# A change to a kernel

A Trainium2 kernel in raw Bass for eight cores. Each change is traced through the code before it is run; then its result is given, and at the end why.

## The inputs

From the reference program:

~~~python
kernel_name = 'mk_macaron_d1_jaxref_r8_66164c'
_drawn_inputs = setup_inputs
def setup_inputs(seed: int=0):
    np.random.seed(seed)
    _w = jnp.asarray
    def _L0_attn_setup():
        import jax, jax.numpy as jnp
        import numpy as np
        B, S, E, H, D = (1, 256, 128, 16, 64)
        LAM_INIT = 0.8
        LN_EPS = 1e-05
        key = jax.random.key(seed)
        ks = jax.random.split(key, 6)
        w = 0.02
        return {'X': jax.random.normal(ks[0], (B, S, E), dtype=jnp.float32), 'Wq': jax.random.normal(ks[1], (H, E, 2 * D), dtype=jnp.float32) * w, 'bq': jnp.zeros((H, 2 * D), dtype=jnp.float32), 'Wk': jax.random.normal(ks[2], (H, E, 2 * D), dtype=jnp.float32) * w, 'bk': jnp.zeros((H, 2 * D), dtype=jnp.float32), 'Wv': jax.random.normal(ks[3], (H, E, D), dtype=jnp.float32) * w, 'bv': jnp.zeros((H, D), dtype=jnp.float32), 'Wo': jax.random.normal(ks[4], (H * D, E), dtype=jnp.float32) * w, 'bo': jnp.zeros((E,), dtype=jnp.float32), 'gamma': jnp.ones((E,), dtype=jnp.float32), 'beta': jnp.zeros((E,), dtype=jnp.float32), 'lam': jnp.float32(0.5)}
    _L0_attn_in = _L0_attn_setup()
    def _L0_ffn_setup():
        import jax, jax.numpy as jnp
        import numpy as np
        NUM_EXPERTS = 8
        HIDDEN = 128
        FFN = 512
        BATCH = 2
        SEQ = 256
        key = jax.random.key(seed)
        k_x, k_g, k_u, k_d = jax.random.split(key, 4)
        scale_in = 1.0 / np.sqrt(HIDDEN)
        scale_mid = 1.0 / np.sqrt(FFN)
        return {'hidden_states': jax.random.normal(k_x, (BATCH, SEQ, HIDDEN), dtype=jnp.float32), 'Wg': jax.random.normal(k_g, (NUM_EXPERTS, HIDDEN, FFN), dtype=jnp.float32) * scale_in, 'Wu': jax.random.normal(k_u, (NUM_EXPERTS, HIDDEN, FFN), dtype=jnp.float32) * scale_in, 'Wd': jax.random.normal(k_d, (NUM_EXPERTS, FFN, HIDDEN), dtype=jnp.float32) * scale_mid}
    _L0_ffn_in = _L0_ffn_setup()
    _d = {'L0_attn_X': _L0_attn_in['X'], 'L0_attn_Wq': _L0_attn_in['Wq'], 'L0_attn_bq': _L0_attn_in['bq'], 'L0_attn_Wk': _L0_attn_in['Wk'], 'L0_attn_bk': _L0_attn_in['bk'], 'L0_attn_Wv': _L0_attn_in['Wv'], 'L0_attn_bv': _L0_attn_in['bv'], 'L0_attn_Wo': _L0_attn_in['Wo'], 'L0_attn_bo': _L0_attn_in['bo'], 'L0_attn_gamma': _L0_attn_in['gamma'], 'L0_attn_beta': _L0_attn_in['beta'], 'L0_attn_lam': _L0_attn_in['lam'], 'L0_ffn_Wg': _L0_ffn_in['Wg'], 'L0_ffn_Wu': _L0_ffn_in['Wu'], 'L0_ffn_Wd': _L0_ffn_in['Wd']}
    _x0 = _d['L0_attn_X']
    _d['L0_attn_X'] = jax.random.normal(jax.random.fold_in(jax.random.key(seed), 1), (8, 512, 128), dtype=_x0.dtype)
    del _x0
    return _d
def setup_inputs(seed=0):
    import zlib
    import numpy as np
    out = dict(_drawn_inputs(seed))
    spreads = {'L0_attn_bq': (0.0, 0.8),
     'L0_attn_bk': (0.0, 2.0),
     'L0_attn_bv': (0.0, 0.672),
     'L0_attn_bo': (0.0, 0.27),
     'L0_attn_gamma': (1.0, 0.577),
     'L0_attn_beta': (0.0, 0.605)}
    factors = {'L0_attn_Wq': 8.0, 'L0_attn_Wk': 8.0, 'L0_attn_Wv': 7.524}
    for name, (base, spread) in spreads.items():
        noise = np.random.default_rng([zlib.crc32(name.encode()), seed]).standard_normal(out[name].shape)
        drawn = base * np.exp(spread * noise) if base else spread * noise
        out[name] = jnp.asarray(drawn.astype(out[name].dtype))
    for name, factor in factors.items():
        out[name] = (out[name] * factor).astype(out[name].dtype)
    return out
~~~

## The kernel

This version passes the check below. Parts that the changes do not touch are left out, as marked.

~~~python
from contextlib import ExitStack
import concourse.bass as bass
from concourse import mybir
F32 = mybir.dt.float32
F32R = mybir.dt.float32r
ALU = mybir.AluOpType
ACT = mybir.ActivationFunctionType
AX_X = mybir.AxisListType.X
P = 128
CORES = 8
LN_EPS = 1e-5
FFN_SCALE = 0.5
ATTN_SCALE = 1.0 - 0.8
DMA = 16
def f32(ap):
    return ap.bitcast(F32)
def three_pass(nc, out, w_hi, w_lo, m_hi, m_lo, start, stop, low_ready=None, same_group=False):
    nc.tensor.matmul(out, w_hi, m_hi, start=start, stop=False, skip_group_check=same_group)
    nc.tensor.matmul(out, w_lo, m_hi, start=False, stop=False, skip_group_check=same_group)
    if low_ready is not None:
        nc.tensor.wait_ge(*low_ready)
    return nc.tensor.matmul(out, w_hi, m_lo, start=False, stop=stop, skip_group_check=same_group)
def wait(engine, semaphore, count):
    if count > 0:
        engine.wait_ge(semaphore, count)
# ... lines 26 to 32 left out
    def sem(self, name):
        return self.ctx.enter_context(self.nc.semaphore(name))
# ... lines 35 to 37 left out
def program(nc, m, ctx, X, Wq, bq, Wk, bk, Wv, bv, Wo, bo, gamma, beta, lam, Wg, Wu, Wd, out):
    NE, E, F = Wg.shape
    S = X.shape[1]
    J = S // P
    H, _, D2 = Wq.shape
    D = Wv.shape[2]
    FC = F // P
    NC = NE * FC
    PASSES = 2
    PAIRS = H // 2
    QT = J
    SLOTS = H * QT
    SCORE_SCALE = D ** -0.5
# ... lines 51 to 57 stand in the diff
    HALF = J // HALVES
    HS = HALF * P
    ident = m.sb("ident", [P, P])
    x_a, x_b = m.sb("x_a", [P, J, E]), m.sb("x_b", [P, J, E])
    z, z_hi, z_lo = m.sb("z", [P, J, E]), m.sb("z_hi", [P, S], F32R), m.sb("z_lo", [P, S], F32R)
    bn, mv, rstd = m.sb("bn", [P, J, 6]), m.sb("mv", [P, J, 2]), m.sb("rstd", [P, J])
    var_eps, minus_half = m.sb("var_eps", [P, J]), m.sb("minus_half", [P, J])
    turn_T, y = m.sb("turn_T", [P, S]), m.sb("y", [P, J, E])
    act_warm = m.sb("act_warm", [P, 1])
    raw = [m.sb(f"raw_{n}", [P, RING, F]) for n in "gud"]
    w_hi = [m.sb(f"w{n}_hi", [P, RING, F], F32R) for n in "gud"]
    w_lo = [m.sb(f"w{n}_lo", [P, RING, F], F32R) for n in "gud"]
    wqk_hi, wqk_lo = m.sb("wqk_hi", [P, H, 2 * P], F32R), m.sb("wqk_lo", [P, H, 2 * P], F32R)
    wv_hi, wv_lo = m.sb("wv_hi", [P, H, D], F32R), m.sb("wv_lo", [P, H, D], F32R)
    wo_hi, wo_lo = m.sb("wo_hi", [P, PAIRS, E], F32R), m.sb("wo_lo", [P, PAIRS, E], F32R)
    bq_s, bk_s, bo_s = m.sb("bq_s", [P, H]), m.sb("bk_s", [P, H]), m.sb("bo_s", [P, 1])
    bv_s = m.sb("bv_s", [P, PAIRS])
# ... lines 75 to 77 left out
    gamma_b, beta_b = m.sb("gamma_b", [P, 1, E]), m.sb("beta_b", [P, 1, E])
    q_hi, q_lo = m.sb("q_hi", [P, KB, S], F32R), m.sb("q_lo", [P, KB, S], F32R)
    k_hi, k_lo = m.sb("k_hi", [P, KB, S], F32R), m.sb("k_lo", [P, KB, S], F32R)
    v_sb = m.sb("v_sb", [P, J, H, D])
    neg_max, sums, recips = m.sb("neg_max", [P, E1, 2]), m.sb("sums", [P, E1, 2]), m.sb("recips", [P, E1, 2])
    e1, e2 = m.sb("e1", [P, E1, S]), m.sb("e2", [P, E2, S])
    room = m.sb("room", [P, HB * J * S])
    probs_kq = room[:].rearrange("p (n k q) -> p n k q", n=HB, k=J)
# ... lines 86 to 89 left out
    o_hi, o_lo = m.sb("o_hi", [P, S], F32R), m.sb("o_lo", [P, S], F32R)
    gate, hid = e1[:, 0:2], e1[:, 2:4]
    held = [t[:, n] for t in (k_hi, k_lo, q_hi, q_lo) for n in range(KB)]
    h_hi, h_lo = held[0:NH], held[NH:2 * NH]
    psA = [m.ps(f"psA{i}", [P, 2, S]) for i in range(2)]
    psT, psO, psY, psM = m.ps("psT", [P, J, P]), m.ps("psO", [P, S]), m.ps("psY", [P, S]), m.ps("psM", [P, S])
    psG, psU = [psA[0][:, n] for n in range(2)], [psA[1][:, n] for n in range(2)]
    psD = psY
    psH = [psM[:, 0:HS], psO[:, 0:HS]]
    tiles = [slice(half * HALF, (half + 1) * HALF) for half in range(HALVES)]
    cols = [slice(half * HS, (half + 1) * HS) for half in range(HALVES)]
# ... lines 101 to 104 left out
    w_hi_done, w_first, w_split, w_hi_dve = m.sem("w_hi_done"), m.sem("w_first"), m.sem("w_split"), m.sem("w_hi_dve")
    in_bias, in_rows, rows_turned = m.sem("in_bias"), m.sem("in_rows"), m.sem("rows_turned")
    a_hi_done, a_lo_done, bias_done = m.sem("a_hi_done"), m.sem("a_lo_done"), m.sem("bias_done")
    stats_done, mean_done, var_done, rstd_done = m.sem("stats_done"), m.sem("mean_done"), m.sem("var_done"), m.sem("rstd_done")
    z_done, zT_done, z_hi_done, z_lo_done = m.sem("z_done"), m.sem("zT_done"), m.sem("z_hi_done"), m.sem("z_lo_done")
    g_done, u_done, d_done = m.sem("g_done"), m.sem("u_done"), m.sem("d_done")
    gate_done, hid_done, h_hi_done, h_lo_done = m.sem("gate_done"), m.sem("hid_done"), m.sem("h_hi_done"), m.sem("h_lo_done")
    dT_copied, dT_back, x_done = m.sem("dT_copied"), m.sem("dT_back"), m.sem("x_done")
    m_filled, m_hi, m_read = m.sem("m_filled"), m.sem("m_hi"), m.sem("m_read")
    v_read_act, v_read_dve = m.sem("v_read_act"), m.sem("v_read_dve")
# ... lines 115 to 125 stand in the diff
    A_STEP = {FC * (2 + n // 2) + 1 + n % 2: piece for n, piece in enumerate(A_PIECES)}
    a_in = [m.sem(f"a_in{n}") for n in range(len(A_PIECES))]
    ROW_LOADS, BIASES = 4, 3
    TURN_ROWS, TAKE_ROWS = 12, 14
    FIRST_SPLITS = {0: [(0, 2), (1, 0)], 1: [(1, 1)], 2: [(1, 2)]}
    def piece_of(piece):
        kind, first, end = piece
        at = slice(first, end)
        if kind == "v":
            return raw_v[:, at], wv_hi[:, at], wv_lo[:, at]
        if kind == "o":
            return raw_o[:, at], wo_hi[:, at], wo_lo[:, at]
# ... lines 138 to 146 stand in the diff
        return (u, (0, 1, None, 2)[r]) if c < NC and r != 2 and e > 0 and u < PASSES * NE and (f, c) != (0, NC - 1) else None
    def loads(u):
        return 3 * DMA * (u // RING)
    def lo_count(u):
        return 3 * u
    FIRST = [("k", 0), ("q", 0), ("k", 1), ("q", 1)]
    FIRST_BANK = [psT[:].rearrange("p k q -> p (k q)"), psO[:], psA[1][:, 0], psM[:]]
# ... lines 154 to 160 stand in the diff
    M_HEADS = [use for use in M_ORDER if use[0] != "v"]
    def v_of(bank):
        return bank.rearrange("p (h d) -> p h d", d=D)
    def filled(use):
        return m_filled, M_ORDER.index(use) + 1
    def read(use):
        if use[0] == "v":
            on = on_vector(use)
            return (v_read_dve if on else v_read_act), sum(on_vector(("v", k)) == on for k in range(use[1] + 1))
        return m_read, M_HEADS.index(use) + 1
    V_ON_DVE = (1, 3, 5, 7)
# ... lines 172 to 225 stand in the diff
        def load_use(u):
            s = u % RING
            if u == RING:
                sp.wait_ge(w_first, 3)
            elif u > RING:
                sp.wait_ge(w_split, lo_count(u - RING))
# ... lines 232 to 273 left out
        for half in range(HALVES):
            sp.wait_ge(x_done, HALVES + half + 1)
            sp.dma_start(out_v[:, tiles[half]], x_b[:, tiles[half]]).then_inc(out_done, DMA)
        sp.wait_ge(out_done, HALVES * DMA)
    @block.gpsimd
    def _(pool):
        def norm_scale(norm):
# ... lines 281 to 286 stand in the diff
            else:
                pool.wait_ge(w_hi_done, 3 * (u if u < LATE_U else u - 1) + k + 1)
            nc.gpsimd.tensor_tensor(w_lo[k][:, u % RING], raw[k][:, u % RING], f32(w_hi[k][:, u % RING]),
                                    ALU.subtract).then_inc(w_split, 1)
# ... lines 291 to 296 left out
        def feed_forward(f):
            for c in range(NC):
                if (due := split_due(f, c)) is not None:
                    split_low(*due)
                if f == 0 and c - 1 in A_STEP and A_STEP[c - 1][0] != "q":
                    split_attention(A_PIECES.index(A_STEP[c - 1]), A_STEP[c - 1])
# ... lines 303 to 319 left out
        for norm in NORMS[0:2]:
# ... lines 321 to 324 left out
        for norm in NORMS[2:4]:
            norm_scale(norm)
        for i in range(SLOTS + MIX):
            if (past := slot_due(i, MIX)) is not None:
                mix(past)
            if i == LAST_SPLIT:
# ... lines 331 to 338 stand in the diff
        def norm_stats(norm, part):
            n, at = NORMS.index(norm), tiles[norm[2]]
            if norm[0:2] == ("z", 1):
                dve.wait_ge(x_done, norm[2] + 1)
            if norm[0:2] == ("z", 0):
                dve.wait_ge(x_in[norm[2]], DMA)
            for j in range(J)[at]:
                last = nc.vector.bn_stats(bn[:, j], part(j))
# ... lines 347 to 353 left out
        def norm_z(norm, part):
            dve.wait_ge(rstd_done, NORMS.index(norm) + 1)
            for j in range(J)[tiles[norm[2]]]:
                nc.vector.tensor_scalar(z[:, j], part(j), mv[:, j, 0:1], rstd[:, j:j + 1],
                                        ALU.subtract, ALU.mult).then_inc(z_done, 1)
        def low_z(n, half):
            dve.wait_ge(z_hi_done, HALVES * n + half + 1)
            nc.vector.tensor_tensor(z_lo[:, cols[half]], psH[half], f32(z_hi[:, cols[half]]), ALU.subtract).then_inc(z_lo_done, 1)
# ... lines 362 to 364 left out
        def small_biases():
# ... lines 366 to 374 left out
            nc.vector.tensor_scalar(bv_s[:], psT[:, 0, 2 * H:2 * H + PAIRS], one_minus_lam[:], None, ALU.mult).then_inc(bias_done, 1)
        def split_q(n, piece):
            source, hi, lo = piece_of(piece)
            dve.wait_ge(a_hi_done, n + 1)
            nc.vector.scalar_tensor_tensor(lo, source, SCORE_SCALE, f32(hi), ALU.mult, ALU.subtract).then_inc(a_lo_done, 1)
        def hidden(g):
# ... lines 381 to 390 stand in the diff
                    hidden(NC * f + c)
                if f == 0 and c == 0:
                    low_first(2)
                if c >= 1:
                    low_h(NC * f + c - 1)
                if f == 0 and c == TAKE_ROWS:
# ... lines 397 to 407 stand in the diff
            hi, lo, bias = (q_hi, q_lo, bq_s) if kind == "q" else (k_hi, k_lo, bk_s)
            nc.vector.scalar_tensor_tensor(lo[:, k % KB], psM_, bias[:, k:k + 1], f32(hi[:, k % KB]), ALU.add, ALU.subtract).then_inc(m_read, 1)
        def copy_v(use):
            half, st = divmod(use[1], J)
            dve.wait_ge(*filled(use))
            nc.vector.tensor_copy(v_sb[:, st, half * HV:(half + 1) * HV], v_of(psM[:])).then_inc(v_read_dve, 1)
        def maximum(i):
            for n in range(2):
                dve.wait_ge(scores, 2 * i + n + 1)
                nc.vector.tensor_reduce(neg_max[:, i % E1, n:n + 1], psA[i % 2][:, n], axis=AX_X, op=ALU.max, negate=True).then_inc(max_done, 1)
        def reciprocals(i):
            dve.wait_ge(exp_done, 2 * i + 2)
            nc.vector.reciprocal(recips[:, i % E1], sums[:, i % E1]).then_inc(recip_done, 1)
            if scaled_by_vector(i):
                dve.wait_ge(recip_done, i + 1)
                nc.vector.tensor_scalar(e2[:, i % E2], e2[:, i % E2], recips[:, i % E1, 1:2], minus_lam[:],
                                        ALU.mult, ALU.mult).then_inc(e2_dve, 1)
        def mix(i):
# ... lines 426 to 442 stand in the diff
        def output_stats(half):
            dve.wait_ge(y_turned, half + 1)
            norm_stats(("y", 0, half), turned_y)
        def scale_output(half):
            for j in range(J)[tiles[half]]:
                last = nc.vector.scalar_tensor_tensor(y[:, j], turned_y(j), mv[:, j, 0:1], gamma_b[:, 0], ALU.subtract, ALU.mult)
            last.then_inc(y_scaled, 1)
        def output(half):
            dve.wait_ge(rstd_done, NORMS.index(("y", 0, half)) + 1)
            dve.wait_ge(y_scaled, half + 1)
            for j in range(J)[tiles[half]]:
                last = nc.vector.scalar_tensor_tensor(x_a[:, j], y[:, j], rstd[:, j:j + 1], x_a[:, j], ALU.mult, ALU.add)
            last.then_inc(x2_done, 1)
        def attention():
            for half in range(HALVES):
# ... lines 458 to 473 stand in the diff
                    use = M_AT[i - M_READ]
                    if use[0] != "v":
# ... lines 476 to 507 stand in the diff
            for half in range(HALVES):
                norm_z(("z", n, half), lambda j: x[:, j])
        for half in range(HALVES):
            norm_stats(("z", 0, half), lambda j: x_a[:, j])
        for half in range(HALVES):
            norm_z(("z", 0, half), lambda j: x_a[:, j])
        low_z(0, 0)
        low_first(0)
        low_z(0, 1)
        low_first(1)
# ... lines 518 to 524 stand in the diff
            if u < RING:
# ... lines 526 to 532 stand in the diff
            act.wait_ge(a_in[n], DMA)
            scale = SCORE_SCALE if A_PIECES[n][0] == "q" else 1.0
            nc.scalar.activation(hi, source, ACT.Copy, scale=scale).then_inc(a_hi_done, 1)
        def high_z(n, half):
            act.wait_ge(zT_done, HALVES * n + half + 1)
            nc.scalar.activation(z_hi[:, cols[half]], psH[half], ACT.Copy).then_inc(z_hi_done, 1)
# ... lines 539 to 549 stand in the diff
                    gates(NC * f + c)
                if c >= 1:
                    high_h(NC * f + c - 1)
                if f == 0 and c in FIRST_SPLITS:
                    for u, k in FIRST_SPLITS[c]:
                        split_high(u, k)
                if (due := split_due(f, c)) is not None:
                    split_high(*due)
# ... lines 558 to 565 stand in the diff
            kind, k = use
            act.wait_ge(*filled(use))
            wait(act, scores, 2 * QT * (k - KB + 1))
            hi, bias = (q_hi, bq_s) if kind == "q" else (k_hi, bk_s)
            nc.scalar.activation(hi[:, k % KB], psM_, ACT.Identity, bias=bias[:, k:k + 1]).then_inc(m_hi, 1)
# ... lines 571 to 574 left out
        def exps(i):
            wait(act, probs_T, i - E1 + 1)
            if i >= E2:
                act.wait_ge(*mixed(i - E2))
            for n, e in enumerate((e1[:, i % E1], e2[:, i % E2])):
                act.wait_ge(max_done, 2 * i + n + 1)
                nc.scalar.activation(e, psA[i % 2][:, n], ACT.Exp, bias=neg_max[:, i % E1, n:n + 1],
                                     accum_out=sums[:, i % E1, n:n + 1]).then_inc(exp_done, 1)
        def copy_p(i):
            h, qt = ORDER[i]
            wait(act, pv_done, (h - HB) // 2 + 1)
            act.wait_ge(probs_T, i + 1)
            nc.scalar.activation(probs_kq[:, h % HB, :, qt * P:(qt + 1) * P], bank_t(i), ACT.Copy).then_inc(copied_act, 1)
        def high_o(g):
# ... lines 589 to 621 stand in the diff
        high_z(0, 0)
        split_high(0, 0)
        high_z(0, 1)
        split_high(0, 1)
        feed_forward(0)
        nc.scalar.activation(act_warm[:], ident[:, 0:1], ACT.Exp)
# ... lines 628 to 651 stand in the diff
            pe.wait_ge(z_lo_done, HALVES)
            nc.tensor.matmul(psG[0], chunk(w_hi[0], 0), z_lo[:], start=False, stop=False)
            pe.wait_ge(w_first, 1)
            nc.tensor.matmul(psG[0], chunk(w_lo[0], 0), z_hi[:], start=False, stop=True).then_inc(g_done, 1)
            pe.wait_ge(w_hi_done, 2)
            nc.tensor.matmul(psU[0], chunk(w_hi[1], 0), z_hi[:], start=True, stop=False)
            nc.tensor.matmul(psU[0], chunk(w_hi[1], 0), z_lo[:], start=False, stop=False)
            pe.wait_ge(w_first, 2)
# ... lines 660 to 676 stand in the diff
            for c in range(NC + DOWN):
                g = NC * f + c
                if g == 0:
                    first_gate_up()
                elif c < NC:
                    if c % FC == 0:
                        pe.wait_ge(w_split, lo_count(g // FC) - 1)
# ... lines 684 to 693 left out
        def turn_back(half):
            for j in range(HALF):
                last = nc.tensor.matmul(psH[half][:, j * P:(j + 1) * P], turn_T[:, half * HS + j * P:half * HS + (j + 1) * P], ident[:],
                                        start=True, stop=True, is_transpose=True)
            return last
# ... lines 699 to 709 left out
        def score(i):
# ... lines 711 to 714 left out
            if i == 1:
                pe.wait_ge(*read(FIRST[2]))
            wait(pe, exp_done, 2 * (i - 1))
            for step, (q, k) in enumerate(((q_hi, k_hi), (q_hi, k_lo), (q_lo, k_hi))):
                if qt == 0 and step > 0:
                    pe.wait_ge(*read(("k" if step == 1 else "q", h)))
                for softmax, rows in enumerate((slice(0, D), slice(D, P))):
                    last = nc.tensor.matmul(psA[i % 2][:, softmax], q[rows, n, at], k[rows, n], start=step == 0, stop=step == 2)
# ... lines 723 to 731 stand in the diff
            else:
                wait_copied(i)
            pe.wait_ge(*mixed(i))
            for kt in range(J):
                last = nc.tensor.matmul(bank_t(i)[:, kt], e1[:, i % E1, kt * P:(kt + 1) * P], ident[:], start=True, stop=True, is_transpose=True)
            last.then_inc(probs_T, 1)
        def weigh_v(g, kt):
            if kt == 0:
                wait(pe, o_lo_done, g)
                wait_copied(2 * QT * (g + 1))
            for head in range(2):
                h = 2 * g + head
                last = nc.tensor.matmul(psO[head * D:(head + 1) * D], v_sb[:, kt, h], probs_kq[:, h % HB, kt],
# ... lines 745 to 771 stand in the diff
            pe.wait_ge(z_hi_done, 2 * HALVES)
# ... lines 773 to 783 stand in the diff
                for kt, lag in enumerate(WEIGH):
                    if (g := pair_due(i, lag)) is not None:
# ... lines 786 to 805 stand in the diff
    import numpy as _np
    import concourse.bacc as _bacc
# ... lines 808 to 823 left out
~~~

## The check

Each version is built for the chip and then run in the instruction-level simulator with its race detector on. The run must end, and the outputs must be finite and agree with the reference within bounds. A version can fail by a data race, a semaphore race, a deadlock, NaN or inf, wrong values, a read of memory that it has not written, or a refusal by the build. The simulator fills memory that was never written with NaN and refuses most reads of bytes that still belong to an earlier tile.

## Change 1, to the kernel above

~~~diff
--- before.py
+++ after.py
@@ -51,7 +51,7 @@
     assert D2 == 2 * D == P and E == P and FC == 4 and SCORE_SCALE == 0.125 and H % 4 == 0
     RING = 2
     NH = 5
-    KB, HB = 3, 4
+    KB, HB = 4, 4
     E1, E2 = 5, 4
     HALF_SLOTS = 4
     HALVES = 2
@@ -115,11 +115,11 @@
     scores, max_done, exp_done, recip_done = m.sem("scores"), m.sem("max_done"), m.sem("exp_done"), m.sem("recip_done")
     e1_scaled, e2_dve, e2_pool, probs_dve, probs_pool = (
         m.sem(n) for n in ("e1_scaled", "e2_dve", "e2_pool", "probs_dve", "probs_pool"))
-    probs_T, copied_act, copied_dve = m.sem("probs_T"), m.sem("copied_act"), m.sem("copied_dve")
+    probs_T, copied_act = m.sem("probs_T"), m.sem("copied_act")
     pv_done, o_hi_done, o_lo_done, wo_done = m.sem("pv_done"), m.sem("o_hi_done"), m.sem("o_lo_done"), m.sem("wo_done")
     y_T_done, y_turned, y_scaled, residual_done, x2_done = (
         m.sem(n) for n in ("y_T_done", "y_turned", "y_scaled", "residual_done", "x2_done"))
-    NORMS = [("z", 0, 0), ("z", 0, 1), ("z", 1, 0), ("z", 1, 1), ("y", 0, 0), ("y", 0, 1), ("z", 2, 0), ("z", 2, 1)]
+    NORMS = [("z", 0, 0), ("z", 0, 1), ("z", 1, 0), ("z", 1, 1), ("y", 0, 0), ("z", 2, 0), ("y", 0, 1), ("z", 2, 1)]
     X_v, out_v = X[0].rearrange("(p j) e -> p j e", j=J), out[0].rearrange("(p j) e -> p j e", j=J)
     A_PIECES = [(kind, 4 * n, 4 * n + 4) for n in range(H // 4) for kind in "qk"]
     A_PIECES += [("v", 0, H // 2), ("v", H // 2, H), ("o", 0, PAIRS // 2), ("o", PAIRS // 2, PAIRS)]
@@ -138,9 +138,21 @@
         cols = slice(0, P) if kind == "q" else slice(P, 2 * P)
         return raw_qk[:, at, cols], wqk_hi[:, at, cols], wqk_lo[:, at, cols]
     DOWN = 4
-    IDLE_TURNS = [(26, 4, 4), (22, 3, 7), (45, 2, 7)]
+    IDLE_TURNS = [(26, 4, 4), (22, 3, 7), (10, 0, 4)]
+    HEAD = FC
+    def unit_half(g):
+        return (g - NC) // HEAD if NC <= g < NC + 2 * HEAD else None
+    def unit_cols(g):
+        return slice(0, S) if unit_half(g) is None else cols[unit_half(g)]
+    def room_of(g):
+        return slice(0, S) if unit_half(g) is None else slice(0, HS)
+    def chunk_of(g):
+        return g if g < NC + HEAD else g - HEAD
+    def units(chunks):
+        return chunks if chunks <= NC else chunks + HEAD
     def chunk(w, g):
-        return w[:, g // FC % RING, g % FC * P:(g % FC + 1) * P]
+        c = chunk_of(g)
+        return w[:, c // FC % RING, c % FC * P:(c % FC + 1) * P]
     def split_due(f, c):
         e, r = divmod(c, FC)
         u = NE * f + e + 1
@@ -154,7 +166,7 @@
     HV = H // 2
     M_AT = {2 * n + 1: ("v", n) for n in range(2 * J)}
     for h in range(H - 2):
-        early = {H - 4: (0, 1), H - 3: (-1, 0)}.get(h, (0, 2))
+        early = {H - 4: (0, 1), H - 3: (-2, -1)}.get(h, (0, 2))
         M_AT[h * QT + early[0]] = ("k", h + 2)
         M_AT[h * QT + early[1]] = ("q", h + 2)
     M_ORDER = FIRST + [M_AT[i] for i in sorted(M_AT)]
@@ -172,54 +184,48 @@
     def on_vector(use):
         return use[1] in V_ON_DVE
     MIX, MIX_V, TURN, COPY, M_READ = 1, 3, 4, 5, 1
-    WEIGH = [(13, 13), (15, 13), (17, 14), (19, 14)]
-    O_HIGH, O_LOW, O_PROJECT = (20, 15), (21, 16), (22, 17)
-    LAST = PAIRS - 1
-    ORDER = [(h, qt) for h in range(2 * LAST) for qt in range(QT)] + [(2 * LAST + n, qt) for half in tiles for n in range(2) for qt in range(QT)[half]]
-    TURNED_LAST, COPIED_LAST = SLOTS + 1, SLOTS + 2
-    HALF_AT = (COPIED_LAST, COPIED_LAST + 1)
-    LAST_O_HIGH, LAST_PROJECT, LAST_Y, LAST_TURN = 1, 2, 3, 3
+    WEIGH = [(13, 13), (15, 14), (17, 14), (19, 15)]
+    O_HIGH, O_LOW, O_PROJECT = (20, 16), (21, 17), (22, 18)
+    LAST = PAIRS - 2
+    LATE_HEADS = range(2 * LAST, H)
+    ORDER = [(h, qt) for h in range(2 * LAST) for qt in range(QT)] + [(h, qt) for half in tiles for h in LATE_HEADS for qt in range(QT)[half]]
+    ITEMS = [(g, half) for half in range(HALVES) for g in range(LAST, PAIRS)]
+    ITEM_BANK = [psM, psO, psO, psO]
+    WEIGH_ITEM, HIGH_ITEM, LOW_ITEM, PROJECT_ITEM = {57: (0, 0), 58: (0, 1), 61: (1, 0), 62: (1, 1)}, {59: 0, 63: 1}, {59: 0}, {60: 0}
     SPARE_T = SLOTS - HALF_SLOTS
-    ATTN_STEPS = HALF_AT[1] + LAST_TURN + 1
-    DVE_STEPS = COPIED_LAST + 1
     LATE_U = NE + 1
     LATE_STEP = {20: 0, 24: 1, 28: 2}
     LAST_SPLIT = 10
+    RESIDUAL_STEP = 56
+    EARLY_RECIP = {SLOTS - 2: [SLOTS - 5, SLOTS - 4], SLOTS - 1: [SLOTS - 3]}
     def slot_due(i, lag):
         return i - lag if 0 <= i - lag < SLOTS else None
-    def turned_at(i):
-        return [s for s in range(SLOTS) if min(s + TURN, TURNED_LAST) == i]
-    def copied_at(i):
-        return [s for s in range(SLOTS) if min(s + COPY, COPIED_LAST) == i]
     def pair_due(i, lags):
         for g in range(LAST):
             if i == 2 * QT * g + lags[g == LAST - 1]:
                 return g
         return None
+    def recips_at(i):
+        return EARLY_RECIP.get(i, [i - MIX] if i >= MIX else [])
     def bank_t(i):
         if i >= SPARE_T:
             n, bank = divmod(i - SPARE_T, 2)
             return psA[n][:, bank].rearrange("p (k q) -> p k q", q=P)
         return psT[:]
-    def half_due(i, lag):
-        return HALF_AT.index(i - lag) if i - lag in HALF_AT else None
-    SCALED_V, SCALED_LESS, MIXED_V = (0, 2), (2,), (3,)
-    COPIED_V = (SLOTS - 3, SLOTS - 1)
+    SCALED_V, SCALED_LESS, MIXED_V, MIXED_LAST = (0, 2), (2,), (3,), SLOTS - 2
     def scaled_by_vector(i):
-        return i == SLOTS - 1 or i % QT in SCALED_V and i % (2 * QT) not in SCALED_LESS
-    def copied_by_vector(i):
-        return i in COPIED_V
+        return i % QT in SCALED_V and i % (2 * QT) not in SCALED_LESS
     def mixed_by_vector(i):
-        return i % QT in MIXED_V
-    def count(which, i):
-        return sum(s % QT in which for s in range(i + 1))
+        return i % QT in MIXED_V or i == MIXED_LAST
+    def vector_mixed(i):
+        return sum(mixed_by_vector(s) for s in range(i + 1))
     def pool_mixed(i):
-        return i + 1 - count(MIXED_V, i)
+        return i + 1 - vector_mixed(i)
     def e2_scaled(i):
         by_vector = sum(scaled_by_vector(s) for s in range(i + 1))
         return (e2_dve, by_vector) if scaled_by_vector(i) else (e2_pool, i + 1 - by_vector)
     def mixed(i):
-        return (probs_dve, count(MIXED_V, i)) if mixed_by_vector(i) else (probs_pool, pool_mixed(i))
+        return (probs_dve, vector_mixed(i)) if mixed_by_vector(i) else (probs_pool, pool_mixed(i))
     block = ctx.enter_context(nc.Block())
     @block.sync
     def _(sp):
@@ -281,6 +287,11 @@
             n, at = NORMS.index(norm), tiles[norm[2]]
             pool.wait_ge(var_done, n + 1)
             nc.gpsimd.tensor_tensor(rstd[:, at], var_eps[:, at], minus_half[:, at], ALU.pow).then_inc(rstd_done, 1)
+        def last_z(half):
+            norm_scale(("z", 2, half))
+            pool.wait_ge(rstd_done, NORMS.index(("z", 2, half)) + 1)
+            for j in range(J)[tiles[half]]:
+                nc.gpsimd.tensor_scalar(z[:, j], x_a[:, j], mv[:, j, 0:1], rstd[:, j:j + 1], ALU.subtract, ALU.mult).then_inc(z_done, 1)
         def split_low(u, k):
             if u == LATE_U:
                 pool.wait_ge(w_hi_dve, k + 1)
@@ -331,8 +342,9 @@
                 split_low(NE, 2)
             if i in LATE_STEP:
                 split_low(LATE_U, LATE_STEP[i])
-        for norm in NORMS[4:]:
-            norm_scale(norm)
+        for half in range(HALVES):
+            norm_scale(("y", 0, half))
+            last_z(half)
         feed_forward(1)
     @block.vector
     def _(dve):
@@ -381,10 +393,37 @@
             wait(dve, h_lo_done, g - 1)
             dve.wait_ge(gate_done, g + 1)
             dve.wait_ge(u_done, g + 1)
-            nc.vector.tensor_tensor(hid[:, g % 2], psU[g % 2], gate[:, g % 2], ALU.mult).then_inc(hid_done, 1)
+            at = room_of(g)
+            nc.vector.tensor_tensor(hid[:, g % 2, at], psU[g % 2][:, at], gate[:, g % 2, at], ALU.mult).then_inc(hid_done, 1)
         def low_h(g):
             dve.wait_ge(h_hi_done, g + 1)
-            nc.vector.tensor_tensor(h_lo[g % NH], hid[:, g % 2], f32(h_hi[g % NH]), ALU.subtract).then_inc(h_lo_done, 1)
+            at = room_of(g)
+            nc.vector.tensor_tensor(h_lo[g % NH][:, at], hid[:, g % 2, at], f32(h_hi[g % NH][:, at]), ALU.subtract).then_inc(h_lo_done, 1)
+        def back_to_x(f, x_from, x_to):
+            for half in range(HALVES):
+                at = tiles[half]
+                dve.wait_ge(dT_back, HALVES * f + half + 1)
+                nc.vector.scalar_tensor_tensor(x_to[:, at], psH[half].rearrange("p (j e) -> p j e", e=E), FFN_SCALE, x_from[:, at],
+                                               ALU.mult, ALU.add).then_inc(x_done, 1)
+        def second_feed_forward():
+            low_z(2, 0)
+            output_stats(1)
+            scale_output(1)
+            output(1)
+            dve.wait_ge(x2_done, 2)
+            norm_stats(("z", 2, 1), lambda j: x_a[:, j])
+            for n in range(HEAD):
+                hidden(NC + n)
+                if n >= 1:
+                    low_h(NC + n - 1)
+            low_h(NC + HEAD - 1)
+            low_z(2, 1)
+            for n in range(HEAD, NC + HEAD + 1):
+                if n < NC + HEAD:
+                    hidden(NC + n)
+                if n > HEAD:
+                    low_h(NC + n - 1)
+            back_to_x(1, x_a, x_b)
         def feed_forward(f, x_from, x_to):
             for c in range(NC + 1):
                 if c < NC:
@@ -397,11 +436,7 @@
                     small_biases()
                 if f == 0 and c - 1 in A_STEP and A_STEP[c - 1][0] == "q":
                     split_q(A_PIECES.index(A_STEP[c - 1]), A_STEP[c - 1])
-            for half in range(HALVES):
-                at = tiles[half]
-                dve.wait_ge(dT_back, HALVES * f + half + 1)
-                nc.vector.scalar_tensor_tensor(x_to[:, at], psH[half].rearrange("p (j e) -> p j e", e=E), FFN_SCALE, x_from[:, at],
-                                               ALU.mult, ALU.add).then_inc(x_done, 1)
+            back_to_x(f, x_from, x_to)
         def low_m(use, psM_=psM[:]):
             kind, k = use
             dve.wait_ge(m_hi, M_HEADS.index(use) + 1)
@@ -426,17 +461,14 @@
             dve.wait_ge(*e2_scaled(i))
             nc.vector.scalar_tensor_tensor(e1[:, i % E1], e1[:, i % E1], recips[:, i % E1, 0:1], e2[:, i % E2],
                                            ALU.mult, ALU.add).then_inc(probs_dve, 1)
-        def copy_p(i):
-            h, qt = ORDER[i]
-            wait(dve, pv_done, (h - HB) // 2 + 1)
-            dve.wait_ge(probs_T, i + 1)
-            nc.vector.tensor_copy(probs_kq[:, h % HB, :, qt * P:(qt + 1) * P], bank_t(i)).then_inc(copied_dve, 1)
         def low_o(g):
             dve.wait_ge(o_hi_done, g + 1)
             nc.vector.scalar_tensor_tensor(o_lo[:], psO[:], bv_s[:, g:g + 1], f32(o_hi[:]), ALU.add, ALU.subtract).then_inc(o_lo_done, 1)
-        def low_last_o(half):
-            dve.wait_ge(o_hi_done, LAST + half + 1)
-            nc.vector.scalar_tensor_tensor(o_lo[:, cols[half]], psH[half], bv_s[:, LAST:LAST + 1], f32(o_hi[:, cols[half]]), ALU.add, ALU.subtract).then_inc(o_lo_done, 1)
+        def low_item(n):
+            _, half = ITEMS[n]
+            dve.wait_ge(o_hi_done, LAST + n + 1)
+            nc.vector.scalar_tensor_tensor(o_lo[:, cols[half]], ITEM_BANK[n][:, 0:HS], bv_s[:, ITEMS[n][0]:ITEMS[n][0] + 1],
+                                           f32(o_hi[:, cols[half]]), ALU.add, ALU.subtract).then_inc(o_lo_done, 1)
         def turned_y(j):
             half, n = divmod(j, HALF)
             return psH[half][:, n * P:(n + 1) * P]
@@ -458,16 +490,18 @@
                 low_z(1, half)
             for use, bank in zip(FIRST[:-1], FIRST_BANK):
                 low_m(use, bank)
-            for i in range(DVE_STEPS):
-                if i < SLOTS:
-                    maximum(i)
+            for i in range(SLOTS):
+                if i == SLOTS - 1:
+                    for past in recips_at(i):
+                        reciprocals(past)
+                maximum(i)
                 if i == 0:
                     low_m(FIRST[-1], FIRST_BANK[-1])
-                if (past := slot_due(i, MIX)) is not None:
-                    reciprocals(past)
-                past = SLOTS - 1 if i == SLOTS else slot_due(i, MIX_V)
-                if past is not None and mixed_by_vector(past) and (past < SLOTS - 1 or i == SLOTS):
-                    mix(past)
+                if i < SLOTS - 1:
+                    for past in recips_at(i):
+                        reciprocals(past)
+                if i >= MIX_V and mixed_by_vector(i - MIX_V):
+                    mix(i - MIX_V)
                 if (g := pair_due(i, O_LOW)) is not None:
                     low_o(g)
                 if i - M_READ in M_AT:
@@ -476,32 +510,28 @@
                         low_m(use)
                     elif on_vector(use):
                         copy_v(use)
-                for past in copied_at(i):
-                    if copied_by_vector(past):
-                        copy_p(past)
+                if i in LOW_ITEM:
+                    low_item(LOW_ITEM[i])
+                if i == RESIDUAL_STEP:
+                    nc.vector.scalar_tensor_tensor(x_a[:], beta_b[:].to_broadcast([P, J, E]), ATTN_SCALE, x_b[:],
+                                                   ALU.mult, ALU.add).then_inc(residual_done, 1)
                 if i in LATE_STEP:
                     k = LATE_STEP[i]
                     dve.wait_ge(loaded[LATE_U % RING], loads(LATE_U))
                     nc.vector.tensor_copy(w_hi[k][:, LATE_U % RING], raw[k][:, LATE_U % RING]).then_inc(w_hi_dve, 1)
-            nc.vector.scalar_tensor_tensor(x_a[:], beta_b[:].to_broadcast([P, J, E]), ATTN_SCALE, x_b[:],
-                                           ALU.mult, ALU.add).then_inc(residual_done, 1)
-            low_last_o(0)
-            low_last_o(1)
+            reciprocals(SLOTS - 2)
+            mix(SLOTS - 2)
+            low_item(1)
+            reciprocals(SLOTS - 1)
+            mix(SLOTS - 1)
+            low_item(2)
             dve.wait_ge(residual_done, 1)
             output_stats(0)
             scale_output(0)
-            output_stats(1)
             output(0)
             dve.wait_ge(x2_done, 1)
             norm_stats(("z", 2, 0), lambda j: x_a[:, j])
-            scale_output(1)
-            output(1)
-            dve.wait_ge(x2_done, 2)
-            norm_stats(("z", 2, 1), lambda j: x_a[:, j])
-            for half in range(HALVES):
-                norm_z(("z", 2, half), lambda j: x_a[:, j])
-            for half in range(HALVES):
-                low_z(2, half)
+            low_item(3)
         def first_norms(n, x):
             for half in range(HALVES):
                 norm_stats(("z", n, half), lambda j: x[:, j])
@@ -518,7 +548,7 @@
         feed_forward(0, x_a, x_b)
         first_norms(1, x_b)
         attention()
-        feed_forward(1, x_a, x_b)
+        second_feed_forward()
     @block.scalar
     def _(act):
         def split_high(u, k):
@@ -526,7 +556,7 @@
                 act.wait_ge(first_in[u][k], DMA)
             else:
                 act.wait_ge(loaded[u % RING], loads(u))
-            wait(act, (g_done, u_done, d_done)[k], FC * (u - RING + 1))
+            wait(act, (g_done, u_done, d_done)[k], units(FC * (u - RING + 1)))
             nc.scalar.activation(w_hi[k][:, u % RING], raw[k][:, u % RING], ACT.Copy).then_inc(w_hi_done, 1)
         def high_attention(n):
             source, hi, _lo = piece_of(A_PIECES[n])
@@ -539,11 +569,33 @@
         def gates(g):
             wait(act, hid_done, g - 1)
             act.wait_ge(g_done, g + 1)
-            nc.scalar.activation(gate[:, g % 2], psG[g % 2], ACT.Silu).then_inc(gate_done, 1)
+            at = room_of(g)
+            nc.scalar.activation(gate[:, g % 2, at], psG[g % 2][:, at], ACT.Silu).then_inc(gate_done, 1)
         def high_h(g):
             wait(act, d_done, g - NH + 1)
             act.wait_ge(hid_done, g + 1)
-            nc.scalar.activation(h_hi[g % NH], hid[:, g % 2], ACT.Copy).then_inc(h_hi_done, 1)
+            at = room_of(g)
+            nc.scalar.activation(h_hi[g % NH][:, at], hid[:, g % 2, at], ACT.Copy).then_inc(h_hi_done, 1)
+        def turn_copies():
+            for half in range(HALVES):
+                nc.scalar.activation(turn_T[:, cols[half]], psD[:, cols[half]], ACT.Copy).then_inc(dT_copied, 1)
+        def second_feed_forward():
+            high_z(2, 0)
+            for n in range(HEAD):
+                gates(NC + n)
+                if n >= 1:
+                    high_h(NC + n - 1)
+            high_h(NC + HEAD - 1)
+            high_z(2, 1)
+            for n in range(HEAD, NC + HEAD + 1):
+                if n < NC + HEAD:
+                    gates(NC + n)
+                if n > HEAD:
+                    high_h(NC + n - 1)
+                if n >= 2 * HEAD and (due := split_due(1, n - HEAD)) is not None:
+                    split_high(*due)
+            act.wait_ge(d_done, 2 * NC + HEAD)
+            turn_copies()
         def feed_forward(f):
             for c in range(NC + 1):
                 if c < NC:
@@ -558,8 +610,7 @@
                 if f == 0 and c in A_STEP:
                     high_attention(A_PIECES.index(A_STEP[c]))
             act.wait_ge(d_done, NC * (f + 1))
-            for half in range(HALVES):
-                nc.scalar.activation(turn_T[:, cols[half]], psD[:, cols[half]], ACT.Copy).then_inc(dT_copied, 1)
+            turn_copies()
             if f == 0:
                 split_high(NE, 2)
         def high_m(use, psM_=psM[:]):
@@ -589,33 +640,42 @@
             wait(act, wo_done, g)
             act.wait_ge(pv_done, g + 1)
             nc.scalar.activation(o_hi[:], psO[:], ACT.Identity, bias=bv_s[:, g:g + 1]).then_inc(o_hi_done, 1)
+        def high_item(n):
+            g, half = ITEMS[n]
+            act.wait_ge(wo_done, LAST + n)
+            act.wait_ge(pv_done, LAST + n + 1)
+            nc.scalar.activation(o_hi[:, cols[half]], ITEM_BANK[n][:, 0:HS], ACT.Identity, bias=bv_s[:, g:g + 1]).then_inc(o_hi_done, 1)
+        def turn_y(half):
+            act.wait_ge(wo_done, LAST + 2 * (half + 1))
+            nc.scalar.activation(turn_T[:, cols[half]], psY[:, cols[half]], ACT.Identity, bias=bo_s[:]).then_inc(y_T_done, 1)
         def attention():
             act.wait_ge(bias_done, 7)
             for use, bank in zip(FIRST, FIRST_BANK):
                 high_m(use, bank)
-            for i in range(ATTN_STEPS):
+            for i in range(SLOTS):
                 if i == COPY:
                     act.wait_ge(a_lo_done, len(A_PIECES))
-                for past in copied_at(i):
-                    if not copied_by_vector(past):
-                        copy_p(past)
+                if i >= COPY:
+                    copy_p(i - COPY)
                 if i - M_READ in M_AT:
                     use = M_AT[i - M_READ]
                     if use[0] != "v":
                         high_m(use)
                     elif not on_vector(use):
                         copy_v(use)
-                if i < SLOTS:
-                    exps(i)
+                exps(i)
                 if (g := pair_due(i, O_HIGH)) is not None:
                     high_o(g)
-                if (half := half_due(i, LAST_O_HIGH)) is not None:
-                    act.wait_ge(wo_done, LAST)
-                    act.wait_ge(pv_done, LAST + half + 1)
-                    nc.scalar.activation(o_hi[:, cols[half]], psH[half], ACT.Identity, bias=bv_s[:, LAST:LAST + 1]).then_inc(o_hi_done, 1)
-                if (half := half_due(i, LAST_Y)) is not None:
-                    act.wait_ge(wo_done, LAST + half + 1)
-                    nc.scalar.activation(turn_T[:, cols[half]], psY[:, cols[half]], ACT.Identity, bias=bo_s[:]).then_inc(y_T_done, 1)
+                if i in HIGH_ITEM:
+                    high_item(HIGH_ITEM[i])
+            copy_p(SLOTS - 5)
+            copy_p(SLOTS - 4)
+            turn_y(0)
+            high_item(2)
+            for i in range(SLOTS - 3, SLOTS):
+                copy_p(i)
+            high_item(3)
+            turn_y(1)
             nc.scalar.activation(act_warm[:], ident[:, 0:1], ACT.Silu)
         act.wait_ge(ident_done, 3)
         nc.scalar.activation(act_warm[:], ident[:, 0:1], ACT.Silu)
@@ -628,24 +688,24 @@
         for half in range(HALVES):
             high_z(1, half)
         attention()
-        for half in range(HALVES):
-            high_z(2, half)
-        feed_forward(1)
+        second_feed_forward()
     @block.tensor
     def _(pe):
         def keep_clock(turns):
             for _ in range(turns):
                 nc.tensor.matmul(psT[:, 0], ident[:], ident[:], start=True, stop=True, is_transpose=True)
+        def transpose_half(n, half):
+            keep_clock(IDLE_TURNS[n][half])
+            for j in range(HALF):
+                pe.wait_ge(z_done, J * n + half * HALF + j + 1)
+                last = nc.tensor.matmul(psH[half][:, j * P:(j + 1) * P], z[:, half * HALF + j], ident[:], start=True, stop=True,
+                                        is_transpose=True)
+            last.then_inc(zT_done, 1)
         def transpose_z(n):
             if n == 1:
                 pe.wait_ge(bias_done, 7)
             for half in range(HALVES):
-                keep_clock(IDLE_TURNS[n][half])
-                for j in range(HALF):
-                    pe.wait_ge(z_done, J * n + half * HALF + j + 1)
-                    last = nc.tensor.matmul(psH[half][:, j * P:(j + 1) * P], z[:, half * HALF + j], ident[:], start=True, stop=True,
-                                            is_transpose=True)
-                last.then_inc(zT_done, 1)
+                transpose_half(n, half)
         def first_gate_up():
             pe.wait_ge(w_hi_done, 1)
             nc.tensor.matmul(psG[0], chunk(w_hi[0], 0), z_hi[:], start=True, stop=False)
@@ -660,17 +720,42 @@
             nc.tensor.matmul(psU[0], chunk(w_lo[1], 0), z_hi[:], start=False, stop=True).then_inc(u_done, 1)
         def gate_up(g, low_ready):
             wait(pe, gate_done, g - 1)
-            three_pass(nc, psG[g % 2], chunk(w_hi[0], g), chunk(w_lo[0], g), z_hi[:], z_lo[:], True, True, low_ready).then_inc(g_done, 1)
+            at, to = unit_cols(g), room_of(g)
+            three_pass(nc, psG[g % 2][:, to], chunk(w_hi[0], g), chunk(w_lo[0], g), z_hi[:, at], z_lo[:, at], True, True, low_ready).then_inc(g_done, 1)
             wait(pe, hid_done, g - 1)
-            three_pass(nc, psU[g % 2], chunk(w_hi[1], g), chunk(w_lo[1], g), z_hi[:], z_lo[:], True, True).then_inc(u_done, 1)
+            three_pass(nc, psU[g % 2][:, to], chunk(w_hi[1], g), chunk(w_lo[1], g), z_hi[:, at], z_lo[:, at], True, True).then_inc(u_done, 1)
         def down(g):
             if g == 0:
                 pe.wait_ge(w_first, 3)
-            elif g % FC == 0:
-                pe.wait_ge(w_split, lo_count(g // FC))
+            elif chunk_of(g) % FC == 0:
+                pe.wait_ge(w_split, lo_count(chunk_of(g) // FC))
             pe.wait_ge(h_lo_done, g + 1)
-            three_pass(nc, psD[:], chunk(w_hi[2], g), chunk(w_lo[2], g), h_hi[g % NH], h_lo[g % NH],
-                       g % NC == 0, g % NC == NC - 1).then_inc(d_done, 1)
+            to = room_of(g)
+            three_pass(nc, psD[:, unit_cols(g)], chunk(w_hi[2], g), chunk(w_lo[2], g), h_hi[g % NH][:, to], h_lo[g % NH][:, to],
+                       g in (0, NC), g in (NC - 1, 2 * NC + HEAD - 1), same_group=g >= NC).then_inc(d_done, 1)
+        def second_feed_forward():
+            keep_clock(IDLE_TURNS[2][HALVES])
+            transpose_half(2, 0)
+            pe.wait_ge(z_hi_done, HALVES * 2 + 1)
+            pe.wait_ge(w_split, lo_count(NE) - 1)
+            for n in range(HEAD):
+                gate_up(NC + n, (z_lo_done, HALVES * 2 + 1) if n == 0 else None)
+            for n in range(HEAD):
+                down(NC + n)
+                if n == 1:
+                    transpose_half(2, 1)
+            pe.wait_ge(z_hi_done, HALVES * 3)
+            for n in range(HEAD, NC + HEAD + DOWN):
+                g = NC + n
+                if n < NC + HEAD:
+                    if n >= 2 * HEAD and chunk_of(g) % FC == 0:
+                        pe.wait_ge(w_split, lo_count(chunk_of(g) // FC) - 1)
+                    gate_up(g, (z_lo_done, HALVES * 3) if n == HEAD else None)
+                if n >= 2 * HEAD:
+                    down(g - DOWN)
+            for half in range(HALVES):
+                pe.wait_ge(dT_copied, HALVES + half + 1)
+                turn_back(half).then_inc(dT_back, 1)
         def feed_forward(f, n):
             keep_clock(IDLE_TURNS[n][HALVES])
             pe.wait_ge(z_hi_done, HALVES * (n + 1))
@@ -723,9 +808,7 @@
                     if step == 2:
                         last.then_inc(scores, 1)
         def wait_copied(slots):
-            by_vector = sum(copied_by_vector(s) for s in range(slots))
-            wait(pe, copied_dve, by_vector)
-            wait(pe, copied_act, slots - by_vector)
+            wait(pe, copied_act, slots)
         def transpose_p(i):
             if i >= SPARE_T:
                 pe.wait_ge(exp_done, 2 * (SLOTS - 1 + (i - SPARE_T) // 2))
@@ -745,27 +828,34 @@
                                         start=(kt == 0), stop=(kt == J - 1))
             if kt == J - 1:
                 last.then_inc(pv_done, 1)
-        def weigh_last(half):
-            if half == 0:
-                pe.wait_ge(*read(M_ORDER[-1]))
-            else:
-                pe.wait_ge(o_lo_done, LAST)
-            wait_copied(SLOTS - 2 * QT + 2 * HALF * (half + 1))
-            for kt in range(J):
+        def weigh_item(n, part):
+            g, half = ITEMS[n]
+            if part == 0:
+                wait_copied(2 * QT * LAST + 2 * QT * half + 2 * QT // 2 * (g - LAST + 1))
+                if n == 0:
+                    pe.wait_ge(*read(M_ORDER[-1]))
+                else:
+                    pe.wait_ge(o_lo_done, LAST + n - (n == 1))
+            for kt in range(J)[part * J // 2:(part + 1) * J // 2]:
                 for head in range(2):
-                    h = 2 * LAST + head
-                    last = nc.tensor.matmul(psH[half][head * D:(head + 1) * D], v_sb[:, kt, h], probs_kq[:, h % HB, kt, cols[half]],
+                    h = 2 * g + head
+                    last = nc.tensor.matmul(ITEM_BANK[n][head * D:(head + 1) * D, 0:HS], v_sb[:, kt, h], probs_kq[:, h % HB, kt, cols[half]],
                                             start=(kt == 0), stop=(kt == J - 1))
-            last.then_inc(pv_done, 1)
-        def project_last(half):
+            if part == 1:
+                last.then_inc(pv_done, 1)
+        def project_item(n):
+            g, half = ITEMS[n]
             if half == 1:
                 pe.wait_ge(y_T_done, 1)
-            pe.wait_ge(o_lo_done, LAST + half + 1)
-            three_pass(nc, psY[:, cols[half]], wo_hi[:, LAST], wo_lo[:, LAST], o_hi[:, cols[half]], o_lo[:, cols[half]],
-                       False, True, same_group=half == 1).then_inc(wo_done, 1)
+            pe.wait_ge(o_lo_done, LAST + n + 1)
+            three_pass(nc, psY[:, cols[half]], wo_hi[:, g], wo_lo[:, g], o_hi[:, cols[half]], o_lo[:, cols[half]],
+                       False, g == PAIRS - 1, same_group=True).then_inc(wo_done, 1)
+        def turn_y_back(half):
+            pe.wait_ge(y_T_done, half + 1)
+            turn_back(half).then_inc(y_turned, 1)
         def project_o(g):
             pe.wait_ge(o_lo_done, g + 1)
-            three_pass(nc, psY[:], wo_hi[:, g], wo_lo[:, g], o_hi[:], o_lo[:], g == 0, g == PAIRS - 1).then_inc(wo_done, 1)
+            three_pass(nc, psY[:], wo_hi[:, g], wo_lo[:, g], o_hi[:], o_lo[:], g == 0, False).then_inc(wo_done, 1)
         def attention():
             pe.wait_ge(a_lo_done, len(A_PIECES))
             keep_clock(IDLE_TURNS[1][HALVES])
@@ -773,11 +863,11 @@
             for n, use in enumerate(FIRST):
                 fill_m(use, FIRST_BANK[n], (z_lo_done, 2 * HALVES) if n == 0 else None)
             score(0)
-            for i in range(ATTN_STEPS):
+            for i in range(SLOTS):
                 if i + 1 < SLOTS:
                     score(i + 1)
-                for past in turned_at(i):
-                    transpose_p(past)
+                if i >= TURN:
+                    transpose_p(i - TURN)
                 if i in M_AT:
                     pe.wait_ge(*read(M_ORDER[M_ORDER.index(M_AT[i]) - 1]))
                     fill_m(M_AT[i])
@@ -786,20 +876,29 @@
                         weigh_v(g, kt)
                 if (g := pair_due(i, O_PROJECT)) is not None:
                     project_o(g)
-                if i in HALF_AT:
-                    weigh_last(HALF_AT.index(i))
-                if (half := half_due(i, LAST_TURN)) is not None:
-                    pe.wait_ge(y_T_done, half + 1)
-                    turn_back(half).then_inc(y_turned, 1)
-                if (half := half_due(i, LAST_PROJECT)) is not None:
-                    project_last(half)
+                if i in WEIGH_ITEM:
+                    weigh_item(*WEIGH_ITEM[i])
+                if i in PROJECT_ITEM:
+                    project_item(PROJECT_ITEM[i])
+            transpose_p(SLOTS - 4)
+            project_item(1)
+            weigh_item(2, 0)
+            weigh_item(2, 1)
+            transpose_p(SLOTS - 3)
+            turn_y_back(0)
+            transpose_p(SLOTS - 2)
+            transpose_p(SLOTS - 1)
+            project_item(2)
+            weigh_item(3, 0)
+            weigh_item(3, 1)
+            project_item(3)
+            turn_y_back(1)
         pe.wait_ge(ident_done, 3)
         transpose_z(0)
         feed_forward(0, 0)
         transpose_z(1)
         attention()
-        transpose_z(2)
-        feed_forward(1, 2)
+        second_feed_forward()
 _INS = ["L0_attn_X", "L0_attn_Wq", "L0_attn_bq", "L0_attn_Wk", "L0_attn_bk", "L0_attn_Wv", "L0_attn_bv", "L0_attn_Wo",
         "L0_attn_bo", "L0_attn_gamma", "L0_attn_beta", "L0_attn_lam", "L0_ffn_Wg", "L0_ffn_Wu", "L0_ffn_Wd"]
 def kernel(**inputs):
~~~

### Trace

**Step 1, the hunks.**
- `KB` 3→4: a fourth block in `q_hi/q_lo/k_hi/k_lo`, and a longer `held`.
- `copied_dve` is removed; `NORMS` is reordered, so the `rstd_done`/`var_done` indices change.
- `unit_cols`, `room_of`, `chunk_of`, `units`: the second feed-forward runs its first four chunks once per half.
- `M_AT` for head 15 moves to steps 50 and 51.
- New schedule: `LAST`=6, `ORDER`, `ITEMS`, `ITEM_BANK`, `EARLY_RECIP`, `recips_at`, `MIXED_LAST`.
- Pool: `last_z` takes over the norm-2 `z` writes.
- Vector: `low_item`, `second_feed_forward`, a loop of 64 steps driven by `recips_at`, then a tail.
- Scalar: `high_item`, `turn_y`, all probability copies, half-width gates.
- Tensor: `weigh_item`, `project_item`, split transposes, half-width matmuls.

**Step 2, sizes.** S=512, so J=QT=4, H=16, SLOTS=64, PAIRS=8, FC=4, NC=32, HALF=2, HS=256. The added SBUF is one 512-column fp32 block in four tensors, 8 KiB per partition. The unprinted allocations prevent a total, so nothing is concluded about space.

**Step 3, KB and the late order.** `ORDER` from 48 is heads 12,12,13,13,14,14,15,15 with qt 0 and 1, then the same heads with qt 2 and 3. Are four head blocks live without reuse? Head k overwrites block k%4 after `wait(act, scores, 2 * QT * (k - KB + 1))`. For k=15 that is 96 scores, so heads 0 to 11 are complete. Fills for 14 are at 48 and 49, for 15 at 50 and 51. `score(52)` issues at step 51 and `score(54)` at 53, each after its fills. No step number collides with a `v` entry (1 to 15, odd). This closes.

**Step 4, weighing pairs 6 and 7.** Item 0 at step 57 waits for 48+4=52 copies; `copy_p(51)` is at Scalar step 56. It also waits for the last `m_read`, so psM is free. Item 1 at step 61 waits for 56 copies and `o_lo_done`≥6, by which `low_o(5)` has read psO. `high_item(0)` needs `wo_done`≥6 and `pv_done`≥7, both from Tensor step 58. `low_item(0)` raises `o_lo_done` to 7, and `project_item(0)` at 60 waits for 7. Item 1's `high_item` waits for `wo_done`≥7, so `o_hi` and `o_lo` have been read. Tail: item 2 waits for `o_lo_done`≥8 and item 3 for 9. The order closes.

**Step 5, accumulation in psY.** `project_item` uses start False, so it relies on bits set by `project_o(0)`, a full-width first write. In the second feed-forward g=32 starts on columns 0:256 and g=36 goes to 256:512 with start False. The Trainium skill on PSUM says the first matmul's clear covers the whole 2 KiB bank in the written quadrants. Thus columns 256:512 have clear bits and the first write there overwrites. For the bits this closes too.

**Step 6, half-width counts.** Units run from g=32 to 67. `chunk_of(36)`=32 and `chunk_of(67)`=63. `units(36)`=40, and chunk 35 is last used by unit 39, whose increment makes 40. Scalar's final wait is `2 * NC + HEAD`=68. These agree.

**Step 7, norms.** Vector takes y0, z0, y1, z1, as the new `NORMS` does; Pool's loop of `norm_scale(("y", 0, half))` and `last_z(half)` has the same order. `last_z` waits on its own `rstd_done`. No fault is seen.

**Step 8, `recips_at`.** Does each slot get exactly one `reciprocals` call? The lines are
`EARLY_RECIP = {SLOTS - 2: [SLOTS - 5, SLOTS - 4], SLOTS - 1: [SLOTS - 3]}` and
`return EARLY_RECIP.get(i, [i - MIX] if i >= MIX else [])`, with MIX=1.
- i=0: none. i=1: [0]. i=30: [29].
- i=60: not a key, so [59]. i=61: not a key, so [60].
- i=62: [59, 60]. i=63: [61].
- Tail: 62, then 63.

Slots 59 and 60 are therefore processed twice. There are 66 increments of `recip_done` for 64 slots.

**Step 9, what the repeat does.** Before i=62, `recip_done` reaches 61. The repeated `reciprocals(59)` rewrites `recips[:, 4]` (59%5) and makes the count 62. The repeated `reciprocals(60)` rewrites `recips[:, 0]`, making 63. Slot 60 is vector-scaled: 60%4=0 is in `SCALED_V`, and 60%8=4 is not in `SCALED_LESS`. So it then executes
`dve.wait_ge(recip_done, i + 1)`, a wait for 61, which was already met before the rewrite. The following `tensor_scalar` reads `recips[:, 0, 1:2]` with no order after the new reciprocal. The Trainium skill on VectorE says the pipeline flush does not make a same-engine read-after-write safe: a [P,1] scalar operand was read stale without a semaphore.

The same instruction also scales `e2[:, 0]` in place a second time by `recips` and `minus_lam`.

**Step 10, the other engine.** Slot 60 is mixed by Pool (`mixed_by_vector(60)` is false: 60%4=0, and 60 is not `MIXED_LAST`=62). Could something order Pool's slot 60 work before the second scaling? Vector's last waits before it are `scores` for `maximum(62)`, which reach `exp_done` for slot 61. `exps(61)` waits for `probs_T`≥57 and `mixed(57)`. That covers Pool through slot 57 only. Slot 60's mix, which has to consume `e2[:, 0]`, is enabled by the first `e2_dve` increment and can run while the second scaling writes the block. Nothing holds the writer until Pool has finished. Pool's mix body is left out; step 9 does not depend on it.

**Step 11, later waits.** The tail's `reciprocals(63)` is pool-scaled (63%4=3). Counts run two ahead: a wait for slot 61's reciprocal (62) is met by the repeat of slot 59, and one for slot 62 (63) by the repeat of slot 60. Any consumer waiting for slot i+1 there could read `recips` before its write. `e2_dve` likewise runs one ahead: `e2_scaled(62)` is met by the repeat for slot 60, so the wait in `mix(62)` no longer orders the read of slot 62's scaled `e2` after that write. Extra increments only let waits pass sooner, so no hang follows. All these increments come from one engine.

**Step 12, weighing.** The repeat is fixed by constants and happens on every schedule. Its first consequence is unordered access to `recips[:, 0]` and `e2[:, 0]` at Vector step 62, then more through counts that run ahead. Slot 60's `e2` scaled twice would also give wrong probabilities for head 12, third in rank because the detector meets the unordered access earlier. The forecast is a data race near the end of the attention loop, with wrong values the alternative.

Verdict before the run: it fails with a data race (chance of passing: 4 in 100).

### Result

The version failed with a data race.

~~~text
RaceCondition: Single-core race (core 0)
WRITE(recips) without proper synchronization with prior op READ(recips) which is Pool instruction #175, but this WRITE is only synchronized with Pool instructions through #168.
Prior Instruction I-505 :  PL TensorScalarPtr wait:S[recip_done]>=60 out=[dt.float32@e2_set+1536:[[2048, 128], [1, 512]]] in=[dt.float32@e2_set+1536:[[2048, 128], [1, 512]], dt.float32@recips_set+9:[[10, 128], [1, 1]], dt.float32@minus_lam_set:[[1, 128], [1, 1]]] op0=AluOpType.mult reverse0=False op1=AluOpType.mult reverse1=False apply_transpose=False is_tensor_scalar_addr=False is_scalar_tensor_tensor=False is_tensor_tensor_scan=False negate_second_output=False  update:S[e2_pool]++1
Current Instruction I-1384 : DVE Reciprocal wait:S[exp_done]>=120 out=[dt.float32@recips_set+8:[[10, 128], [1, 2]]] in=[dt.float32@sums_set+8:[[10, 128], [1, 2]]]  update:S[recip_done]++1
~~~

## Why change 1 failed

Another version passed the same check. Against the failing version:

~~~diff
--- before.py
+++ after.py
@@ -197,7 +197,6 @@
     LATE_STEP = {20: 0, 24: 1, 28: 2}
     LAST_SPLIT = 10
     RESIDUAL_STEP = 56
-    EARLY_RECIP = {SLOTS - 2: [SLOTS - 5, SLOTS - 4], SLOTS - 1: [SLOTS - 3]}
     def slot_due(i, lag):
         return i - lag if 0 <= i - lag < SLOTS else None
     def pair_due(i, lags):
@@ -205,8 +204,6 @@
             if i == 2 * QT * g + lags[g == LAST - 1]:
                 return g
         return None
-    def recips_at(i):
-        return EARLY_RECIP.get(i, [i - MIX] if i >= MIX else [])
     def bank_t(i):
         if i >= SPARE_T:
             n, bank = divmod(i - SPARE_T, 2)
@@ -492,14 +489,12 @@
                 low_m(use, bank)
             for i in range(SLOTS):
                 if i == SLOTS - 1:
-                    for past in recips_at(i):
-                        reciprocals(past)
+                    reciprocals(i - MIX)
                 maximum(i)
                 if i == 0:
                     low_m(FIRST[-1], FIRST_BANK[-1])
-                if i < SLOTS - 1:
-                    for past in recips_at(i):
-                        reciprocals(past)
+                if MIX <= i < SLOTS - 1:
+                    reciprocals(i - MIX)
                 if i >= MIX_V and mixed_by_vector(i - MIX_V):
                     mix(i - MIX_V)
                 if (g := pair_due(i, O_LOW)) is not None:
@@ -519,7 +514,6 @@
                     k = LATE_STEP[i]
                     dve.wait_ge(loaded[LATE_U % RING], loads(LATE_U))
                     nc.vector.tensor_copy(w_hi[k][:, LATE_U % RING], raw[k][:, LATE_U % RING]).then_inc(w_hi_dve, 1)
-            reciprocals(SLOTS - 2)
             mix(SLOTS - 2)
             low_item(1)
             reciprocals(SLOTS - 1)
@@ -849,7 +843,7 @@
                 pe.wait_ge(y_T_done, 1)
             pe.wait_ge(o_lo_done, LAST + n + 1)
             three_pass(nc, psY[:, cols[half]], wo_hi[:, g], wo_lo[:, g], o_hi[:, cols[half]], o_lo[:, cols[half]],
-                       False, g == PAIRS - 1, same_group=True).then_inc(wo_done, 1)
+                       False, n % 2 == 1, same_group=half == 1).then_inc(wo_done, 1)
         def turn_y_back(half):
             pe.wait_ge(y_T_done, half + 1)
             turn_back(half).then_inc(y_turned, 1)
~~~

With `SLOTS`=64, `EARLY_RECIP` gives step 62 the slots 59 and 60 and step 63 the slot 61. The fallback `[i - MIX]` had already given step 60 the slot 59 and step 61 the slot 60. Both run twice, so `recip_done` gains 66 increments for 64 slots.

In the message, `exp_done`>=120 is 2·59+2, and offset 8 is slot 59%5=4. The writer is the repeated `reciprocals(59)`. The reader is Pool's scaling of slot 59, released by `recip_done`>=60 from the first call. Nothing makes Vector wait for that read: Pool is ordered through #168, and the read is #175. The deciding rule is the message's: a rewrite must be ordered after the earlier read.

The passing version drops the table and calls `reciprocals(i - MIX)` once per slot, with slot 63 in the tail. That cures the fault.

The reported rewrite stores the same value, because `sums` of slot 59 is unchanged. A chip could still be harmed (not run): the repeat of slot 60 scales `e2[:, 0]` again unless Pool has already mixed it. The count of 62 is also reached before slot 61's reciprocal, which likely frees Pool to read an old value.

The trace in hindsight. Step 8 decided it: the doubled slots and 66 increments are right.

Step 10 is false at "which reach `exp_done` for slot 61". `score(62)` waits for `exp_done` 2·(62−1)=122, which covers slot 60. `exps(60)` then waits for `mixed(56)`, so "through slot 57 only" should be slot 56; its conclusion that nothing holds the writer stands.

Step 12 is false at "first consequence is unordered access to `recips[:, 0]` and `e2[:, 0]`". The first pair is `recips[:, 4]`, rewritten for slot 59 while Pool's read is unordered. Step 9 saw that rewrite but did not ask who reads the block. Step 12 is also false at "wrong probabilities for head 12": by the `ORDER` of step 3, slots 56 and 57 are head 12, and slot 60 is head 14 with qt 2.

The double scaling and the counts running ahead were not reached by the run; the passing version has neither. Pool's mix body is left out.

To carry over. When a schedule table overrides a default lag, list the slots issued across the override's edge and the tail, and check that each appears once. For any repeat, look for readers on other engines already released by the first call's increment.
